# A change to a kernel

A Trainium2 kernel in raw Bass. Each change is traced through the code before it is run; then its result is given, and at the end why.

## The inputs

The reference program's inputs, by name, type and shape:

~~~text
x: float32 [32, 256, 256]
ctx_1024: float32 [32, 256, 256]
g_xattn: float32 [1]
g_ffn: float32 [1]
L0_xattn_Wq: float32 [256, 1024]
L0_xattn_Wkv: float32 [256, 2048]
L0_xattn_Wout: float32 [1024, 256]
L0_xattn_bout: float32 [256]
L0_ffn_ln1_g: float32 [256]
L0_ffn_ln1_b: float32 [256]
L0_ffn_w1: float32 [1024, 256]
L0_ffn_b1: float32 [1024]
L0_ffn_ln2_g: float32 [1024]
L0_ffn_ln2_b: float32 [1024]
L0_ffn_w2: float32 [256, 1024]
L0_ffn_b2: float32 [256]
~~~

## The kernel

This version passes the check below. Parts that the changes do not touch are left out, as marked.

~~~python
from contextlib import ExitStack
import concourse.bass as bass
from concourse import mybir
F32 = mybir.dt.float32
BF16 = mybir.dt.bfloat16
F16 = mybir.dt.float16
ALU = mybir.AluOpType
ACT = mybir.ActivationFunctionType
AX = mybir.AxisListType
P = 128
D = 256
H = 1024
KD = D // P
KH = H // P
T = 4
TOKENS = 32 * 256
S = TOKENS // (P * T)
LN_EPS = 1e-5
QEPS = 1e-5
QMAX = 127.0
ROUND = 1.5 * 2.0 ** 23
TINY = 2.0 ** -24
NPART = 3
NPROD = NPART * NPART
VEC = 4 * H // P
KINDS = 6
ROWS = 64
SETS = 6
def wait(engine, sem, value):
    if value > 0:
        engine.wait_ge(sem, value)
def live(k):
    return 0 <= k < S
def block_kernel(nc, x, ctx_in, g_x, g_f, Wkv, Wout, bout, ln1_g, ln1_b, w1, b1, ln2_g, ln2_b, w2, b2,
# ... lines 35 to 40 left out
    with stack:
        def sb(name, shape, dt=F32):
            return stack.enter_context(nc.sbuf_tensor(name, shape, dt))
        def sem(name):
            return stack.enter_context(nc.semaphore(name))
# ... lines 46 to 53 left out
        w2T = sb("w2T", [P, KH, D], F16)
# ... lines 55 to 58 left out
        deq = sb("deq", [P, 2])
        deq_inv = sb("deq_inv", [P, 2])
# ... lines 61 to 67 left out
        b2_rows = sb("b2_rows", [P, 2 * D], BF16)
        b1_rows = sb("b1_rows", [P, 2, H], BF16)
# ... lines 70 to 73 left out
        x1 = sb("x1", [P, SETS, T, D])
        res = sb("res", [P, 2, T, D])
        h1 = sb("h1", [P, T, D])
# ... lines 77 to 79 left out
        junk = sb("junk", [P, 2, H], BF16)
        y = sb("y", [P, 2, T, H])
        q2 = sb("q2", [P, T, H], F16)
        q2T = sb("q2T", [P, T, KH, P], F16)
        bn = sb("bn", [P, T, 6])
        gap1 = sb("gap1", [P, T])
        mean1 = sb("mean1", [P, T])
        usum = sb("usum", [P, T])
# ... lines 88 to 107 stand in the diff
        wv_raw, wout_raw = lend(u, 0, KD), lend(u, 1, KH)
        w1_raw, w2_raw = lend(y[:, 1, :, :], 0, KH), lend(y[:, 1, :, :], 1, KD)
        wvT = lend(y[:, 0, :, :], 0, KH)
        slot_a, slot_b, slot_c = [stack.enter_context(nc.psum_tensor(n, [P, 1024], F32))
                                  for n in ("slot_a", "slot_b", "slot_c")]
        bank_q = stack.enter_context(nc.psum_tensor("bank_q", [P, 512], F32))
        bank_f = stack.enter_context(nc.psum_tensor("bank_f", [P, 512], F32))
        parts_q = parts[:, :, 0:KINDS * NPROD].rearrange("p t (q j) -> p t q j", q=KINDS)
        stat_t = stat[:, :, :].rearrange("p q t -> p t q")
        wv_in, wout_in, w1_in, w2_in = sem("wv_in"), sem("wout_in"), sem("w1_in"), sem("w2_in")
        gates_in, vec_in = sem("gates_in"), sem("vec_in")
        g1_in, g2_in = sem("g1_in"), sem("g2_in")
        parts_out, rows_in, bout_in = sem("parts_out"), sem("rows_in"), sem("bout_in")
        consts, rows_zero, vec_zero = sem("consts"), sem("rows_zero"), sem("vec_zero")
        wv_turned, wv_copied = sem("wv_turned"), sem("wv_copied")
        wvo_done, wvo_copied = sem("wvo_done"), sem("wvo_copied")
        tanh_done = sem("tanh_done")
        prep = sem("prep")
        vec_split = sem("vec_split")
        wabs_done, wsum_done = sem("wabs_done"), sem("wsum_done")
        wscaled = sem("wscaled")
        wround_steps, wround_done = sem("wround_steps"), sem("wround_done")
        wT_done, wT_copied = sem("wT_done"), sem("wT_copied")
        x_loaded = [sem("x_loaded0"), sem("x_loaded1")]
        c_loaded = [sem("c_loaded0"), sem("c_loaded1")]
        stored = [sem("stored0"), sem("stored1")]
        q1T_in = sem("q1T_in")
        q2T_in = [sem(f"q2T_in{t}") for t in range(T)]
        ctxT_done, ctxT_copied = sem("ctxT_done"), sem("ctxT_copied")
        attn_done, x1_done = sem("attn_done"), sem("x1_done")
        bn_done, join_steps, var1_done = sem("bn_done"), sem("join_steps"), sem("var1_done")
        var2_done, rstd_done, std_done = sem("var2_done"), sem("rstd_done"), sem("std_done")
# ... lines 140 to 159 stand in the diff
        block = stack.enter_context(nc.Block())
        @block.sync
        def _(sp):
# ... lines 163 to 165 left out
            def load_x(k):
                wait(sp, x1_done, 2 * (k - 1))
                sp.dma_start(x_in[:, k % 2, :], x_v[k]).then_inc(x_loaded[k % 2], 16)
            def turn_first(k):
                wait(sp, q1_done, k + 1)
                wait(sp, hid_done, T * k)
                sp.dma_start_transpose(q1T[:, :, :], q1[:, :, :].rearrange("p t d -> p (t d)")) \
                    .then_inc(q1T_in, 16)
            def turn_second(k, t):
                wait(sp, q2_done, T * k + t + 1)
                wait(sp, ffn_done, T * (k - 1) + t + 1)
                sp.dma_start_transpose(q2T[:, t, :, :], q2[:, t, :]).then_inc(q2T_in[t], 16)
            def store(k, h):
                cols = slice(h * T * D // 2, (h + 1) * T * D // 2)
                wait(sp, final_done, T * k + 2 * h + 2)
# ... lines 181 to 228 left out
            sp.wait_ge(stored[0], 16 * S)
            sp.wait_ge(stored[1], 16 * S)
        @block.gpsimd
        def _(pool):
            nc.gpsimd.memset(vec[:, :], 0.0).then_inc(vec_zero, 1)
            nc.gpsimd.memset(ident_f[:, :], 0.0).then_inc(consts, 1)
            nc.gpsimd.memset(ones_f[:, :], 1.0).then_inc(consts, 1)
            pool.wait_ge(consts, 2)
            nc.gpsimd.affine_select(out=ident_f[:, :], in_=ident_f[:, :], compare_op=ALU.not_equal,
                                    fill=1.0, base=0, pattern=[[-1, P]], channel_multiplier=1) \
                .then_inc(consts, 1)
            pool.wait_ge(consts, 3)
            nc.gpsimd.tensor_copy(ident_b[:, :], ident_f[:, :]).then_inc(consts, 1)
            nc.gpsimd.memset(ones_b[:, :], 1.0).then_inc(consts, 1)
            nc.gpsimd.memset(bout_rows[:, :], 0.0).then_inc(rows_zero, 1)
            nc.gpsimd.memset(half_neg[:, :, :], -0.5).then_inc(consts, 1)
# ... lines 245 to 261 stand in the diff
                def gain_first(k):
                    wait(pool, x1_done, 2 * k + 2)
                    wait(pool, q1_done, k)
                    nc.gpsimd.tensor_tensor(
                        h1[:, :, :], x1[:, k % SETS, :, :],
                        g1_bc[:, :].unsqueeze(1).to_broadcast([P, T, D]), ALU.mult) \
                        .then_inc(gain1_done, 1)
                def gain(k, t):
                    wait(pool, q2_done, T * (k - 2) + t + 1)
# ... lines 271 to 278 stand in the diff
                        two = slice(2 * h, 2 * h + 2)
                        pool.wait_ge(x1_done, h + 1)
                        op = nc.gpsimd.tensor_tensor(
                            h1[:, two, :], x1[:, 0, two, :],
                            g1_bc[:, :].unsqueeze(1).to_broadcast([P, 2, D]), ALU.mult)
                    op.then_inc(gain1_done, 1)
# ... lines 285 to 300 stand in the diff
                body(i)
        @block.scalar
        def _(act):
            act.wait_ge(vec_zero, 1)
            at = 0
            for v in (b1, ln2_g, ln2_b, bout, ln1_g, ln1_b, b2):
                act.dma_start(vec[at:at + v.shape[0] // VEC, :],
                              v.rearrange("(p n) -> p n", n=VEC)).then_inc(vec_in, 16)
                at += v.shape[0] // VEC
            act.dma_start(tg[:, 0:1], g_x.rearrange("(a n) -> a n", a=1).to_broadcast([P, 1])) \
                .then_inc(gates_in, 16)
            act.dma_start(tg[:, 1:2], g_f.rearrange("(a n) -> a n", a=1).to_broadcast([P, 1])) \
                .then_inc(gates_in, 16)
            for n, slot in enumerate((slot_a, slot_b)):
                act.wait_ge(wv_turned, n + 1)
                nc.scalar.copy(wvT[:, 4 * n:4 * n + 4, :].rearrange("p k d -> p (k d)"), slot[:, :]) \
                    .then_inc(wv_copied, 1)
# ... lines 318 to 324 stand in the diff
                half = slice(512 * h, 512 * (h + 1))
                wait(act, ctxT_done, 2 * k + h + 1)
                wait(act, attn_done, 2 * (k - 1) + h + 1)
                nc.scalar.copy(ctxT[:, half], bank_q[:, :]).then_inc(ctxT_copied, 1)
            take_context(0, 0)
            take_context(0, 1)
            act.wait_ge(wvo_done, 1)
            nc.scalar.copy(wvo[:, :, :].rearrange("p k d -> p (k d)"), slot_c[:, 0:KD * D]) \
                .then_inc(wvo_copied, 1)
            def weight_copy(w, n):
                dst = w1T[:, n, :] if w == 0 else \
                    w2T[:, 4 * n:4 * n + 4, :].rearrange("p k d -> p (k d)")
                act.wait_ge(wT_done, 2 * w + n + 1)
                nc.scalar.activation(dst, (slot_a, slot_b)[n][:, :], ACT.Copy, bias=-ROUND) \
                    .then_inc(wT_copied, 1)
# ... lines 340 to 363 stand in the diff
                    wait(act, gain2_done, T * (i - 1) + t + 1)
# ... lines 365 to 371 stand in the diff
                    wait(act, square_done, T * i + t - 1)
                    nc.scalar.activation(junk[:, t % 2, :], u[:, t, :], ACT.Square, scale=-float(H),
                                         bias=usum[:, t:t + 1], accum_out=usq[:, t:t + 1]) \
                        .then_inc(square_done, 1)
# ... lines 376 to 392 left out
                if i == 0:
                    take_context(2, 0)
                    take_rows()
# ... lines 396 to 409 stand in the diff
                if live(i + 3) and i > 0:
                    take_context(i + 3, 0)
                if live(i):
                    gelu(1)
                    square(1)
                    gelu(2)
# ... lines 416 to 426 stand in the diff
        def _(dve):
            dve.wait_ge(vec_in, 16 * 7)
            nc.vector.tensor_copy(vec_parts[:, 0, :], vec[:, :]).then_inc(prep, 1)
            dve.wait_ge(prep, 1)
            nc.vector.tensor_tensor(vec_rest[:, :], vec[:, :], vec_parts[:, 0, :], ALU.subtract) \
# ... lines 432 to 435 left out
            nc.vector.tensor_tensor(vec_rest[:, :], vec_rest[:, :], vec_parts[:, 1, :],
                                    ALU.subtract).then_inc(prep, 1)
# ... lines 438 to 441 left out
            def sum_weights(w):
                dve.wait_ge((w1_in, w2_in)[w], 16)
                nc.vector.tensor_reduce(wsum[:, w:w + 1], raw(w), AX.X, ALU.add,
                                        apply_absolute_value=True).then_inc(wabs_done, 1)
            def scale_weights(w):
                one = slice(w, w + 1)
                base = 4 + 2 * w
# ... lines 449 to 451 left out
                dve.wait_ge(prep, base + 1)
                nc.vector.reciprocal(wscale[:, one], wmean[:, one]).then_inc(prep, 1)
                dve.wait_ge(prep, base + 2)
# ... lines 455 to 460 left out
                nc.vector.tensor_scalar(deq_inv[:, one], wscale[:, one], QMAX * TINY, None, ALU.mult) \
                    .then_inc(wscaled, 1)
            def round_weights(w, n):
                if n == 0:
                    dve.wait_ge(prep, 6 + 2 * w)
                    nc.vector.tensor_scalar(raw(w), raw(w), wscale[:, w:w + 1], ROUND, ALU.mult,
                                            ALU.add).then_inc(wround_steps, 1)
                else:
                    dve.wait_ge(wround_steps, w + 1)
# ... lines 470 to 502 stand in the diff
                        wait(dve, x_loaded[k % 2], 16 * (k // 2 + 1))
                    nc.vector.scalar_tensor_tensor(
                        out=x1[:, k % SETS, 2 * h:2 * h + 2, :].rearrange("p t d -> p (t d)"),
                        in0=attention_bank(k, h), scalar=tg[:, 0:1],
                        in1=x_in[:, k % 2, 512 * h:512 * (h + 1)], op0=ALU.mult, op1=ALU.add) \
                        .then_inc(x1_done, 1)
                def statistics(k, t):
                    if t % 2 == 0:
                        wait(dve, x1_done, 2 * k + t // 2 + 1)
                        wait(dve, join_steps, 3 * k)
# ... lines 513 to 515 left out
                def join(k, n):
                    if n == 0:
                        wait(dve, bn_done, k + 1)
                        wait(dve, std_done, i + 2)
                        wait(dve, split_steps, split_count(i))
                        nc.vector.tensor_tensor(mean1[:, :], bn[:, :, 1], bn[:, :, 4], ALU.add)
                        nc.vector.tensor_tensor(gap1[:, :], bn[:, :, 1], bn[:, :, 4], ALU.subtract)
                        nc.vector.tensor_tensor(var[:, 0, :], bn[:, :, 2], bn[:, :, 5], ALU.add) \
                            .then_inc(join_steps, 1)
                    elif n == 1:
                        wait(dve, join_steps, 3 * k + 1)
                        nc.vector.tensor_scalar(stat[:, 0, :], mean1[:, :], -0.5, None, ALU.mult)
                        nc.vector.tensor_tensor(gap1[:, :], gap1[:, :], gap1[:, :], ALU.mult) \
                            .then_inc(join_steps, 1)
                    elif n == 2:
                        wait(dve, join_steps, 3 * k + 2)
                        nc.vector.scalar_tensor_tensor(
                            out=var[:, 0, :], in0=gap1[:, :], scalar=D / 4.0, in1=var[:, 0, :],
                            op0=ALU.mult, op1=ALU.add).then_inc(join_steps, 1)
                    else:
                        wait(dve, join_steps, 3 * k + 3)
                        nc.vector.tensor_scalar(var[:, 0, :], var[:, 0, :], (1.0 + LN_EPS) / D,
                                                LN_EPS * LN_EPS, ALU.mult, ALU.add) \
                            .then_inc(var1_done, 1)
                def shift_first(k):
                    wait(dve, gain1_done, k + 1)
                    wait(dve, shift1_done, k + 1)
# ... lines 543 to 577 stand in the diff
                    wait(dve, gain2_done, T * k + t + 1)
# ... lines 579 to 620 stand in the diff
                    if t == 0:
# ... lines 622 to 628 stand in the diff
                    scale_weights(0)
                    round_weights(0, 0)
# ... lines 631 to 634 left out
                if i == -2:
# ... lines 636 to 642 left out
                        join(0, n)
                    scale_weights(1)
# ... lines 645 to 660 stand in the diff
                    for n in range(4):
# ... lines 662 to 673 stand in the diff
                    residual(2, 1)
                    statistics(2, 2)
# ... lines 676 to 748 stand in the diff
                    for k in range(KD):
                        turned = nc.tensor.transpose(
                            slot[:, m * D + k * P:m * D + (k + 1) * P],
                            wv_raw[:, k, (4 * n + m) * P:(4 * n + m + 1) * P], ident_f[:, :])
                turned.then_inc(wv_turned, 1)
# ... lines 754 to 760 stand in the diff
                    c = h * T * KD // 2 + b
                    turned = nc.tensor.transpose(bank_q[:, b * P:(b + 1) * P],
                                                 c_in[:, k % 2, c * P:(c + 1) * P],
                                                 ident_f[:, :])
                turned.then_inc(ctxT_done, 1)
            turn_context(0, 0)
# ... lines 767 to 778 left out
            def turn_weights(w, n):
# ... lines 780 to 782 left out
                slot = (slot_a, slot_b)[n]
# ... lines 784 to 789 left out
            turn_context(0, 1)
            sum_weights(0)
            combine(1).then_inc(wvo_done, 1)
            def body(i):
                def attention(k, h):
# ... lines 795 to 801 stand in the diff
                        acc = attention_bank(k, h)[:, (t % 2) * D:(t % 2 + 1) * D]
                        nc.tensor.matmul(acc, ones_b[:, :], bout_rows[:, :], start=True, stop=False)
                        for j in range(KD):
                            b = t * KD + j
                            product = nc.tensor.matmul(acc, ctxT[:, b * P:(b + 1) * P], wvo[:, j, :],
                                                       start=False, stop=(j == KD - 1))
                    product.then_inc(attn_done, 1)
                def turn_rows():
                    wait(pe, split_steps, split_count(i))
                    wait(pe, h1_done, min(i + 1, S))
                    wait(pe, y_done, T * (i - 1))
                    for a in range(2):
                        turned = nc.tensor.transpose(
                            slot_c[:, a * P // 2:(a + 1) * P // 2].bitcast(BF16),
                            parts[:, 2 * a:2 * a + 2, :].rearrange("p t r -> p (t r)"),
                            ident_b[:, :])
                    turned.then_inc(rows_done, 1)
                def correction(k, t):
# ... lines 820 to 826 stand in the diff
                def shift_first(k):
# ... lines 828 to 834 stand in the diff
                    slot = (slot_a, slot_b)[t % 2]
# ... lines 836 to 863 stand in the diff
                    attention(0, 0)
                    attention(0, 1)
                    sum_weights(1)
                    return
                if i == -2:
                    turn_context(1, 0)
# ... lines 870 to 873 left out
                if i == -1:
# ... lines 875 to 878 left out
                    pe.wait_ge(wscaled, 2)
# ... lines 880 to 885 left out
                if i == 0:
                    turn_rows()
                    pe.wait_ge(wT_copied, 4)
                    hidden(0)
                    shift_first(1)
                    hidden(1)
                    attention(2, 0)
                    attention(2, 1)
                    hidden(2)
                    turn_context(3, 0)
# ... lines 896 to 910 stand in the diff
                    correction(i - 1, 1)
                if live(i):
                    hidden(1)
                if live(i - 1):
# ... lines 915 to 934 stand in the diff
        'L0_ffn_ln1_g', 'L0_ffn_ln1_b', 'L0_ffn_w1', 'L0_ffn_b1', 'L0_ffn_ln2_g', 'L0_ffn_ln2_b',
        'L0_ffn_w2', 'L0_ffn_b2']
def kernel(**inputs):
# ... lines 938 to 948 left out
    shape = inputs['x'].shape
# ... lines 950 to 953 left out
~~~

## The check

Each version is built for the chip and then run in the instruction-level simulator with its race detector on. The run must end, and the outputs must be finite and agree with the reference within bounds. A version can fail by a data race, a semaphore race, a deadlock, NaN or inf, wrong values, a read of memory that it has not written, or a refusal by the build. The simulator fills memory that was never written with NaN and refuses most reads of bytes that still belong to an earlier tile.

## Change 1, to the kernel above

~~~diff
--- before.py
+++ after.py
@@ -88,20 +88,15 @@
         usq = sb("usq", [P, T])
         var = sb("var", [P, 2, T])
         rstd = sb("rstd", [P, 2, 2, T])
-        amax1 = sb("amax1", [P, T])
-        amax1_g = sb("amax1_g", [P, T])
-        amax1_inv = sb("amax1_inv", [P, T])
-        s1 = sb("s1", [P, T])
-        d1 = sb("d1", [P, 2, T])
-        amax2 = sb("amax2", [P, T])
-        amax2_g = sb("amax2_g", [P, T])
-        amax2_inv = sb("amax2_inv", [P, T])
-        s2 = sb("s2", [P, T])
-        d2 = sb("d2", [P, 2, T])
+        amax = sb("amax", [P, 2, T])
+        amax_g = sb("amax_g", [P, 2, T])
+        amax_inv = sb("amax_inv", [P, 2, T])
+        scale = sb("scale", [P, 2, T])
+        d12 = sb("d12", [P, 2, 2, T])
         stat = sb("stat", [P, KINDS, T])
         rest = sb("rest", [P, T, KINDS])
         parts = sb("parts", [P, T, ROWS], BF16)
-        rows = sb("rows", [P, 2, P], BF16)
+        rows = sb("rows", [P, 2, 2, P], BF16)
         def lend(buffer, half, blocks):
             return buffer[:, 2 * half:2 * half + 2, :].rearrange("p t n -> p (t n)") \
                 .rearrange("p (k n) -> p k n", k=blocks)
@@ -140,20 +135,22 @@
         split_steps = sem("split_steps")
         rows_done, rows_copied = sem("rows_done"), sem("rows_copied")
         gain1_done, shift1_done, h1_done = sem("gain1_done"), sem("shift1_done"), sem("h1_done")
-        first_steps, first_ready = sem("first_steps"), sem("first_ready")
+        amax1_done = sem("amax1_done")
+        scale_steps, scales_ready = sem("scale_steps"), sem("scales_ready")
         q1_done = sem("q1_done")
         hid_done, gelu_done, square_done = sem("hid_done"), sem("gelu_done"), sem("square_done")
         gain2_done, corr_done, y_done = sem("gain2_done"), sem("corr_done"), sem("y_done")
         amax2_done = sem("amax2_done")
-        second_steps, second_ready = sem("second_steps"), sem("second_ready")
         q2_done = sem("q2_done")
         ffn_done, final_done = sem("ffn_done"), sem("final_done")
         def attention_bank(k, h):
-            if h == 1 and k < 3:
+            if h == 0:
+                return bank_q[:, :]
+            if k < 3:
                 return slot_c[:, 512:1024] if k == 0 else bank_f[:, :]
-            return bank_q[:, :]
-        def second_count(k, pair):
-            return k + 1 if k < S - 1 else k + 1 + pair
+            return slot_b[:, 0:512]
+        def scales_after(i):
+            return i + 2 if i < S else S + 3
         bodies = range(-3, S + 2)
         def split_count(i):
             return 5 * (i + 2)
@@ -245,17 +242,18 @@
             nc.gpsimd.memset(parts[:, :, :], 0.0).then_inc(consts, 1)
             nc.gpsimd.memset(stat[:, :, :], 0.0).then_inc(consts, 1)
             nc.gpsimd.memset(var[:, :, :], 1.0).then_inc(consts, 1)
+            nc.gpsimd.memset(amax[:, :, :], 1.0).then_inc(consts, 1)
             nc.gpsimd.memset(ln1_rows[:, :].bitcast(F32), 0.0).then_inc(rows_zero, 1)
             nc.gpsimd.memset(b2_rows[:, :].bitcast(F32), 0.0).then_inc(rows_zero, 1)
             nc.gpsimd.memset(b1_rows[:, :, :].bitcast(F32), 0.0).then_inc(rows_zero, 1)
             nc.gpsimd.memset(ln2_rows[:, :, :].bitcast(F32), 0.0).then_inc(rows_zero, 1)
-            pool.wait_ge(consts, 9)
+            pool.wait_ge(consts, 10)
             def body(i):
                 def root(j):
                     wait(pool, var1_done, min(j + 2, S))
                     wait(pool, var2_done, j)
-                    wait(pool, first_ready, min(j, S))
-                    wait(pool, second_ready, j - 2)
+                    wait(pool, std_done, j + 1)
+                    wait(pool, scales_ready, scales_after(j - 2))
                     nc.gpsimd.tensor_tensor(rstd[:, j % 2, :, :], var[:, :, :], half_neg[:, :, :],
                                             ALU.pow) \
                         .then_inc(rstd_done, 1)
@@ -271,8 +269,42 @@
                     wait(pool, gelu_done, T * k + t + 1)
                     nc.gpsimd.tensor_tensor(y[:, k % 2, t, :], u[:, t, :], g2_bc[:, :],
                                             ALU.mult).then_inc(gain2_done, 1)
+                def variance(k):
+                    wait(pool, square_done, T * k + T)
+                    wait(pool, std_done, i + 2)
+                    wait(pool, split_steps, split_count(i))
+                    nc.gpsimd.tensor_scalar(stat[:, 2, :], usum[:, :], -1.0 / H, None, ALU.mult)
+                    nc.gpsimd.tensor_scalar(var[:, 1, :], usq[:, :], 1.0 / float(H) ** 3, LN_EPS,
+                                            ALU.mult, ALU.add).then_inc(var2_done, 1)
+                def deviations():
+                    wait(pool, rstd_done, i + 2)
+                    wait(pool, split_steps, split_count(i - 1))
+                    nc.gpsimd.tensor_tensor(stat[:, 1:4:2, :], var[:, :, :], rstd[:, i % 2, :, :],
+                                            ALU.mult).then_inc(std_done, 1)
+                def split(n):
+                    shape = [P, T, KINDS, NPART]
+                    if n == 0:
+                        wait(pool, std_done, min(i + 2, S + 2))
+                        wait(pool, join_steps, 3 * min(i + 2, S))
+                        wait(pool, scales_ready, scales_after(i - 1))
+                        wait(pool, rows_done, i + 1)
+                    else:
+                        wait(pool, split_steps, split_count(i - 1) + n)
+                    if n % 2 == 0:
+                        value = (stat_t, rest[:, :, :], rest[:, :, :])[n // 2]
+                        op = nc.gpsimd.tensor_copy(
+                            parts_q[:, :, :, 3 * (n // 2):3 * (n // 2) + 3],
+                            value.unsqueeze(3).to_broadcast(shape))
+                    else:
+                        value = (stat_t, rest[:, :, :])[n // 2]
+                        op = nc.gpsimd.tensor_tensor(rest[:, :, :], value,
+                                                     parts_q[:, :, :, 3 * (n // 2)], ALU.subtract)
+                    op.then_inc(split_steps, 1)
                 if -1 <= i <= S:
-                    wait(pool, split_steps, split_count(i))
+                    deviations()
+                if -1 <= i <= S + 1:
+                    for n in range(5):
+                        split(n)
                 if i == -2:
                     pool.wait_ge(g1_in, 16)
                     for h in range(2):
@@ -285,16 +317,14 @@
                 if i == 0:
                     pool.wait_ge(g2_in, 16)
                 if live(i - 1):
-                    if i > 1:
-                        gain(i - 1, 2)
                     gain(i - 1, 3)
                 if live(i + 1) and i > -1:
                     gain_first(i + 1)
                 if live(i):
                     gain(i, 0)
                     gain(i, 1)
-                if i == 0:
-                    gain(0, 2)
+                    gain(i, 2)
+                    variance(i)
                 if -1 <= i + 1 <= S:
                     root(i + 1)
             for i in bodies:
@@ -318,7 +348,7 @@
             act.wait_ge(vec_split, 1)
             act.dma_start(parts_dram[:, :].rearrange("j (p n) -> p j n", p=P), vec_parts[:, :, :]) \
                 .then_inc(parts_out, 16)
-            act.wait_ge(consts, 9)
+            act.wait_ge(consts, 10)
             act.wait_ge(gates_in, 32)
             nc.scalar.activation(tg[:, :], tg[:, :], ACT.Tanh).then_inc(tanh_done, 1)
             def take_context(k, h):
@@ -340,24 +370,24 @@
             def body(i):
                 def quantise_first(k, t):
                     if t == 0:
-                        wait(act, first_ready, k + 1)
+                        wait(act, scales_ready, scales_after(k - 1))
                         wait(act, q1T_in, 16 * k)
                     op = nc.scalar.activation(q1[:, t, :], h1[:, t, :], ACT.Copy,
-                                              scale=s1[:, t:t + 1])
+                                              scale=scale[:, 0, t:t + 1])
                     if t == T - 1:
                         op.then_inc(q1_done, 1)
                 def quantise(k, t):
-                    wait(act, second_ready, second_count(k, t // 2))
+                    wait(act, scales_ready, k + 3 + (t // 2 if k == S - 1 else 0))
                     wait(act, q2T_in[t], 16 * k)
                     nc.scalar.activation(q2[:, t, :], y[:, k % 2, t, :], ACT.Copy,
-                                         scale=s2[:, t:t + 1]).then_inc(q2_done, 1)
+                                         scale=scale[:, 1, t:t + 1]).then_inc(q2_done, 1)
                 def take_rows():
                     wait(act, rows_done, i + 2)
-                    wait(act, shift1_done, min(i + 1, S))
-                    wait(act, corr_done, T * (i - 1))
-                    wait(act, hid_done, T * min(i, S))
-                    wait(act, ffn_done, T * (i - 2))
-                    nc.scalar.copy(rows[:, :, :].rearrange("p a n -> p (a n)"),
+                    wait(act, shift1_done, i)
+                    wait(act, corr_done, T * (i - 2))
+                    wait(act, hid_done, T * (i - 1))
+                    wait(act, ffn_done, T * (i - 3))
+                    nc.scalar.copy(rows[:, i % 2, :, :].rearrange("p a n -> p (a n)"),
                                    slot_c[:, 0:P].bitcast(BF16)).then_inc(rows_copied, 1)
                 def gelu(t):
                     wait(act, hid_done, T * i + t + 1)
@@ -365,7 +395,7 @@
                     if t == 0:
                         wait(act, var2_done, i)
                     nc.scalar.activation(u[:, t, :], (slot_a, slot_b)[t % 2][:, :], ACT.Gelu,
-                                         scale=d1[:, i % 2, t:t + 1], accum_out=usum[:, t:t + 1]) \
+                                         scale=d12[:, (i - 1) % 2, 0, t:t + 1], accum_out=usum[:, t:t + 1]) \
                         .then_inc(gelu_done, 1)
                 def square(t):
                     wait(act, gelu_done, T * i + t + 1)
@@ -396,14 +426,16 @@
                     take_context(2, 1)
                 if live(i - 2):
                     quantise(i - 2, 0)
+                    if i == S + 1:
+                        quantise(i - 2, 1)
+                        quantise(i - 2, 2)
+                        quantise(i - 2, 3)
+                if i > 0:
+                    take_rows()
+                if live(i - 2) and i <= S:
                     quantise(i - 2, 1)
-                if 0 < i <= S:
-                    take_rows()
-                if live(i - 2):
                     quantise(i - 2, 2)
                     quantise(i - 2, 3)
-                if i == S + 1:
-                    take_rows()
                 if live(i):
                     gelu(0)
                     square(0)
@@ -416,11 +448,13 @@
                     square(2)
                 if i == 0:
                     take_context(3, 0)
+                if live(i + 3) and i > 0:
+                    take_context(i + 3, 1)
                 if live(i):
                     gelu(3)
                     square(3)
-                if live(i + 3) and i > -3:
-                    take_context(i + 3, 1)
+                if i == 0:
+                    take_context(3, 1)
             for i in bodies:
                 body(i)
         @block.vector
@@ -470,33 +504,6 @@
                     nc.vector.tensor_scalar(raw(w), raw(w), ROUND + 1.0, ROUND - 1.0, ALU.min,
                                             ALU.max).then_inc(wround_done, 1)
             def body(i):
-                def deviations():
-                    wait(dve, rstd_done, i + 2)
-                    wait(dve, split_steps, split_count(i - 1))
-                    nc.vector.tensor_tensor(stat[:, 1:4:2, :], var[:, :, :], rstd[:, i % 2, :, :],
-                                            ALU.mult) \
-                        .then_inc(std_done, 1)
-                def split(n):
-                    shape = [P, T, KINDS, NPART]
-                    if n == 0:
-                        wait(dve, std_done, min(i + 2, S + 2))
-                        wait(dve, join_steps, 3 * min(i + 2, S))
-                        wait(dve, first_ready, min(i + 1, S))
-                        wait(dve, second_ready, second_count(i - 2, 1))
-                        wait(dve, var2_done, min(i, S))
-                        wait(dve, rows_done, i + 1)
-                    else:
-                        wait(dve, split_steps, split_count(i - 1) + n)
-                    if n % 2 == 0:
-                        value = (stat_t, rest[:, :, :], rest[:, :, :])[n // 2]
-                        op = nc.vector.tensor_copy(
-                            parts_q[:, :, :, 3 * (n // 2):3 * (n // 2) + 3],
-                            value.unsqueeze(3).to_broadcast(shape))
-                    else:
-                        value = (stat_t, rest[:, :, :])[n // 2]
-                        op = nc.vector.tensor_tensor(rest[:, :, :], value,
-                                                     parts_q[:, :, :, 3 * (n // 2)], ALU.subtract)
-                    op.then_inc(split_steps, 1)
                 def residual(k, h):
                     wait(dve, attn_done, 2 * k + h + 1)
                     if h == 0:
@@ -543,35 +550,10 @@
                     nc.vector.tensor_tensor(h1[:, :, :].rearrange("p t d -> p (t d)"),
                                             h1[:, :, :].rearrange("p t d -> p (t d)"),
                                             slot_c[:, :], ALU.add).then_inc(h1_done, 1)
-                def first(k, n):
-                    if n == 0:
-                        wait(dve, h1_done, k + 1)
-                        nc.vector.tensor_reduce(amax1[:, :], h1[:, :, :], AX.X, ALU.max,
-                                                apply_absolute_value=True).then_inc(first_steps, 1)
-                    elif n == 1:
-                        wait(dve, first_steps, 4 * k + 1)
-                        nc.vector.tensor_tensor(amax1_g[:, :], amax1[:, :], rstd[:, i % 2, 0, :],
-                                                ALU.mult).then_inc(first_steps, 1)
-                    elif n == 2:
-                        wait(dve, first_steps, 4 * k + 2)
-                        nc.vector.tensor_scalar(amax1_g[:, :], amax1_g[:, :], QEPS, None, ALU.max) \
-                            .then_inc(first_steps, 1)
-                    elif n == 3:
-                        wait(dve, first_steps, 4 * k + 3)
-                        nc.vector.reciprocal(amax1_inv[:, :], amax1_g[:, :]).then_inc(first_steps, 1)
-                    else:
-                        wait(dve, first_steps, 4 * k + 4)
-                        wait(dve, gelu_done, T * (k - 1))
-                        wait(dve, q1_done, k)
-                        if k == 0:
-                            dve.wait_ge(wscaled, 1)
-                        nc.vector.tensor_scalar(stat[:, 4, :], amax1_inv[:, :], deq_inv[:, 0:1], None,
-                                                ALU.mult)
-                        nc.vector.tensor_scalar(d1[:, k % 2, :], amax1_g[:, :], deq[:, 0:1], None,
-                                                ALU.mult)
-                        nc.vector.scalar_tensor_tensor(
-                            out=s1[:, :], in0=amax1_inv[:, :], scalar=QMAX * TINY,
-                            in1=rstd[:, i % 2, 0, :], op0=ALU.mult, op1=ALU.mult).then_inc(first_ready, 1)
+                def first_max(k):
+                    wait(dve, h1_done, k + 1)
+                    nc.vector.tensor_reduce(amax[:, 0, :], h1[:, :, :], AX.X, ALU.max,
+                                            apply_absolute_value=True).then_inc(amax1_done, 1)
                 def row(k, t):
                     line = y[:, k % 2, t, :]
                     wait(dve, corr_done, T * k + t + 1)
@@ -579,42 +561,38 @@
                     nc.vector.tensor_tensor(line, line, slot_c[:, :], ALU.add).then_inc(y_done, 1)
                 def row_max(k, t):
                     wait(dve, y_done, T * k + t + 1)
-                    nc.vector.tensor_reduce(amax2[:, t:t + 1], y[:, k % 2, t, :], AX.X, ALU.max,
+                    nc.vector.tensor_reduce(amax[:, 1, t:t + 1], y[:, k % 2, t, :], AX.X, ALU.max,
                                             apply_absolute_value=True).then_inc(amax2_done, 1)
-                def second(k, n, those=slice(0, T)):
-                    base = 4 * (k + those.start // 2)
-                    if n == 0:
-                        wait(dve, amax2_done, T * k + those.stop)
-                        nc.vector.tensor_tensor(amax2_g[:, those], amax2[:, those],
-                                                rstd[:, i % 2, 1, those], ALU.mult).then_inc(second_steps, 1)
-                    elif n == 1:
-                        wait(dve, second_steps, base + 1)
-                        nc.vector.tensor_scalar(amax2_g[:, those], amax2_g[:, those], QEPS, None,
-                                                ALU.max).then_inc(second_steps, 1)
-                    elif n == 2:
-                        wait(dve, second_steps, base + 2)
-                        if k == 0:
-                            dve.wait_ge(wscaled, 2)
-                        nc.vector.reciprocal(amax2_inv[:, those], amax2_g[:, those]) \
-                            .then_inc(second_steps, 1)
-                        nc.vector.tensor_scalar(d2[:, k % 2, those], amax2_g[:, those], deq[:, 1:2],
-                                                None, ALU.mult).then_inc(second_steps, 1)
-                    else:
-                        wait(dve, second_steps, base + 4)
-                        wait(dve, q2_done, T * (k - 1) + those.stop)
-                        nc.vector.tensor_scalar(stat[:, 5, those], amax2_inv[:, those],
-                                                deq_inv[:, 1:2], None, ALU.mult)
-                        nc.vector.scalar_tensor_tensor(
-                            out=s2[:, those], in0=amax2_inv[:, those], scalar=QMAX * TINY,
-                            in1=rstd[:, i % 2, 1, those], op0=ALU.mult, op1=ALU.mult) \
-                            .then_inc(second_ready, 1)
-                def variance(k):
-                    wait(dve, square_done, T * k + T)
-                    wait(dve, std_done, i + 2)
+                def scales(kinds=slice(0, 2), those=slice(0, T)):
+                    shape = [P, kinds.stop - kinds.start, those.stop - those.start]
+                    base = 3 * (i + 1 + (those.start > 0))
+                    one = (slice(None), kinds, those)
+                    power = rstd[:, i % 2, kinds, those]
+                    if kinds.start == 0:
+                        wait(dve, amax1_done, i + 2)
+                    wait(dve, amax2_done, T * (i - 1) + those.stop)
+                    wait(dve, rstd_done, i + 2)
                     wait(dve, split_steps, split_count(i))
-                    nc.vector.tensor_scalar(stat[:, 2, :], usum[:, :], -1.0 / H, None, ALU.mult)
-                    nc.vector.tensor_scalar(var[:, 1, :], usq[:, :], 1.0 / float(H) ** 3, LN_EPS,
-                                            ALU.mult, ALU.add).then_inc(var2_done, 1)
+                    nc.vector.tensor_tensor(amax_g[one], amax[one], power, ALU.mult) \
+                        .then_inc(scale_steps, 1)
+                    wait(dve, scale_steps, base + 1)
+                    nc.vector.tensor_scalar(amax_g[one], amax_g[one], QEPS, None, ALU.max) \
+                        .then_inc(scale_steps, 1)
+                    wait(dve, scale_steps, base + 2)
+                    nc.vector.reciprocal(amax_inv[one], amax_g[one]).then_inc(scale_steps, 1)
+                    wait(dve, gelu_done, T * i)
+                    nc.vector.tensor_tensor(d12[:, i % 2, kinds, those], amax_g[one],
+                                            deq[:, kinds].unsqueeze(2).to_broadcast(shape), ALU.mult)
+                    wait(dve, scale_steps, base + 3)
+                    wait(dve, q1_done, min(i + 1, S))
+                    wait(dve, q2_done, T * (i - 2) + those.stop)
+                    nc.vector.tensor_tensor(stat[:, kinds.start + 4:kinds.stop + 4, those],
+                                            amax_inv[one],
+                                            deq_inv[:, kinds].unsqueeze(2).to_broadcast(shape),
+                                            ALU.mult)
+                    nc.vector.scalar_tensor_tensor(
+                        out=scale[one], in0=amax_inv[one], scalar=QMAX * TINY, in1=power,
+                        op0=ALU.mult, op1=ALU.mult).then_inc(scales_ready, 1)
                 def final(k, t):
                     if t % 2 == 0:
                         wait(dve, ffn_done, T * k + t + 2)
@@ -622,7 +600,7 @@
                         wait(dve, stored[k % 2], 32 * (k // 2))
                     nc.vector.scalar_tensor_tensor(
                         out=res[:, k % 2, t, :], in0=bank_f[:, D * (t % 2):D * (t % 2 + 1)],
-                        scalar=d2[:, k % 2, t:t + 1], in1=x1[:, k % SETS, t, :], op0=ALU.mult,
+                        scalar=d12[:, (k + 1) % 2, 1, t:t + 1], in1=x1[:, k % SETS, t, :], op0=ALU.mult,
                         op1=ALU.add).then_inc(final_done, 1)
                 if i == -3:
                     sum_weights(0)
@@ -645,16 +623,14 @@
                     round_weights(1, 0)
                     return
                 if i == -1:
-                    deviations()
-                    for n in range(5):
-                        split(n)
                     residual(1, 0)
                     statistics(1, 0)
                     statistics(1, 1)
                     round_weights(1, 1)
                     shift_first(0)
-                    for n in range(5):
-                        first(0, n)
+                    first_max(0)
+                    dve.wait_ge(wscaled, 2)
+                    scales()
                     residual(1, 1)
                     statistics(1, 2)
                     statistics(1, 3)
@@ -662,12 +638,9 @@
                         join(1, n)
                     return
                 if i == 0:
-                    deviations()
-                    for n in range(5):
-                        split(n)
                     shift_first(1)
-                    for n in range(5):
-                        first(1, n)
+                    first_max(1)
+                    scales()
                     residual(2, 0)
                     statistics(2, 0)
                     statistics(2, 1)
@@ -676,73 +649,55 @@
                     statistics(2, 3)
                     for n in range(4):
                         join(2, n)
-                    variance(0)
-                    return
-                splitting = i <= S + 1
-                if i <= S:
-                    deviations()
-                if splitting:
-                    split(0)
+                    return
                 if live(i + 2):
                     residual(i + 2, 0)
-                if splitting:
-                    split(1)
-                if live(i + 2):
                     statistics(i + 2, 0)
-                if splitting:
-                    split(2)
-                if live(i + 2):
                     statistics(i + 2, 1)
-                if splitting:
-                    split(3)
-                if live(i - 3):
-                    final(i - 3, 2)
-                if splitting:
-                    split(4)
-                if live(i - 3):
-                    final(i - 3, 3)
-                if live(i + 2):
                     residual(i + 2, 1)
                     statistics(i + 2, 2)
                     statistics(i + 2, 3)
+                if i == S + 2:
+                    final(i - 3, 2)
+                    final(i - 3, 3)
                 if live(i - 1):
                     row(i - 1, 0)
                     row_max(i - 1, 0)
+                    if live(i - 3):
+                        final(i - 3, 2)
+                        final(i - 3, 3)
                     row(i - 1, 1)
                     row_max(i - 1, 1)
                     if i == S:
-                        for n in range(4):
-                            second(i - 1, n, slice(0, 2))
+                        scales(slice(1, 2), slice(0, 2))
                     row(i - 1, 2)
                     row_max(i - 1, 2)
-                if live(i - 1):
                     row(i - 1, 3)
                     row_max(i - 1, 3)
+                if i == S + 1:
+                    final(i - 3, 2)
+                    final(i - 3, 3)
                 if live(i - 2):
                     final(i - 2, 0)
                     final(i - 2, 1)
                 if live(i + 1):
                     shift_first(i + 1)
-                for n in range(4):
-                    if live(i + 2):
+                if live(i + 2):
+                    for n in range(4):
                         join(i + 2, n)
-                if live(i):
-                    variance(i)
                 if live(i + 1):
-                    first(i + 1, 0)
-                for n in range(4):
-                    if i == S:
-                        second(i - 1, n, slice(2, 4))
-                    elif live(i - 1):
-                        second(i - 1, n)
-                    if live(i + 1):
-                        first(i + 1, n + 1)
+                    first_max(i + 1)
+                    scales()
+                if i == S - 1:
+                    scales(slice(1, 2))
+                if i == S:
+                    scales(slice(1, 2), slice(2, 4))
             for i in bodies:
                 body(i)
             body(S + 2)
         @block.tensor
         def _(pe):
-            pe.wait_ge(consts, 9)
+            pe.wait_ge(consts, 10)
             pe.wait_ge(wv_in, 16)
             for n, slot in enumerate((slot_a, slot_b)):
                 for m in range(4):
@@ -754,7 +709,7 @@
             def turn_context(k, h):
                 if h == 0:
                     wait(pe, c_loaded[k % 2], 16 * (k // 2 + 1))
-                    wait(pe, x1_done, 2 * k)
+                    wait(pe, x1_done, 2 * k - 1)
                 else:
                     wait(pe, ctxT_copied, 2 * k + 1)
                 for b in range(T * KD // 2):
@@ -795,7 +750,7 @@
                     if h == 0:
                         wait(pe, ctxT_copied, 2 * k + 2)
                     elif k > 2:
-                        wait(pe, x1_done, 2 * k + 1)
+                        wait(pe, gelu_done, T * (k - 2))
                     else:
                         wait(pe, x1_done, 2 * k)
                     for t in (2 * h, 2 * h + 1):
@@ -820,7 +775,7 @@
                     wait(pe, rows_copied, k + 3)
                     wait(pe, y_done, T * k + t)
                     for n in range(2):
-                        terms = nc.tensor.matmul(slot_c[:, 512 * n:512 * (n + 1)], rows[:, t // 2, :],
+                        terms = nc.tensor.matmul(slot_c[:, 512 * n:512 * (n + 1)], rows[:, (k + 1) % 2, t // 2, :],
                                                  ln2_rows[:, t % 2, 512 * n:512 * (n + 1)],
                                                  start=True, stop=True)
                     terms.then_inc(corr_done, 1)
@@ -828,7 +783,7 @@
                     wait(pe, rows_copied, k + 1)
                     wait(pe, y_done, T * (k - 1))
                     for a in range(2):
-                        terms = nc.tensor.matmul(slot_c[:, 512 * a:512 * (a + 1)], rows[:, a, :],
+                        terms = nc.tensor.matmul(slot_c[:, 512 * a:512 * (a + 1)], rows[:, (k - 1) % 2, a, :],
                                                  ln1_rows[:, :], start=True, stop=True)
                     terms.then_inc(shift1_done, 1)
                 def hidden(t):
@@ -836,28 +791,29 @@
                     if t == 0:
                         wait(pe, q1T_in, 16 * (i + 1))
                         wait(pe, rows_copied, i + 2)
+                    if t == 1 and i > 0:
+                        wait(pe, x1_done, 2 * min(i + 3, S))
                     wait(pe, gelu_done, T * i + t - 1)
                     for n in range(2):
                         half = slice(512 * n, 512 * (n + 1))
-                        nc.tensor.matmul(slot[:, half], rows[:, t // 2, :], b1_rows[:, t % 2, half],
-                                         start=True, stop=False)
+                        nc.tensor.matmul(slot[:, half], rows[:, i % 2, t // 2, :],
+                                         b1_rows[:, t % 2, half], start=True, stop=False)
                         for k in range(KD):
                             product = nc.tensor.matmul(slot[:, half], q1T[:, t * KD + k, :],
                                                        w1T[:, k, half], start=False,
                                                        stop=(k == KD - 1))
                     product.then_inc(hid_done, 1)
-                def second_product(k, pair):
-                    wait(pe, final_done, T * k + 2 * pair)
-                    for t in (2 * pair, 2 * pair + 1):
-                        acc = bank_f[:, (t % 2) * D:(t % 2 + 1) * D]
-                        wait(pe, q2T_in[t], 16 * (k + 1))
-                        for j in range(KH):
-                            nc.tensor.matmul(acc, q2T[:, t, j, :], w2T[:, j, :], start=(j == 0),
-                                             stop=False)
-                        wait(pe, rows_copied, k + 4)
-                        nc.tensor.matmul(acc, rows[:, pair, :],
-                                         b2_rows[:, (t % 2) * D:(t % 2 + 1) * D], start=False,
-                                         stop=True).then_inc(ffn_done, 1)
+                def second_product(k, t):
+                    acc = bank_f[:, D * (t % 2):D * (t % 2 + 1)]
+                    wait(pe, final_done, T * k + 2 * (t // 2))
+                    wait(pe, q2T_in[t], 16 * (k + 1))
+                    for j in range(KH):
+                        nc.tensor.matmul(acc, q2T[:, t, j, :], w2T[:, j, :], start=(j == 0),
+                                         stop=False)
+                    wait(pe, rows_copied, k + 4)
+                    nc.tensor.matmul(acc, rows[:, k % 2, t // 2, :],
+                                     b2_rows[:, D * (t % 2):D * (t % 2 + 1)], start=False,
+                                     stop=True).then_inc(ffn_done, 1)
                 if i == -3:
                     pe.wait_ge(wvo_copied, 1)
                     pe.wait_ge(bout_in, 16)
@@ -896,15 +852,18 @@
                     hidden(3)
                     turn_context(3, 1)
                     attention(3, 0)
-                    return
-                if live(i + 2):
-                    attention(i + 2, 1)
+                    attention(3, 1)
+                    return
+                if live(i + 3):
+                    turn_context(i + 3, 0)
                 if i <= S + 1:
                     turn_rows()
+                if live(i - 3):
+                    second_product(i - 3, 2)
                 if live(i - 1):
                     correction(i - 1, 0)
-                if live(i + 3) and i > -3:
-                    turn_context(i + 3, 0)
+                if live(i - 3):
+                    second_product(i - 3, 3)
                 if live(i):
                     hidden(0)
                 if live(i - 1):
@@ -915,20 +874,23 @@
                     correction(i - 1, 2)
                 if live(i):
                     hidden(2)
+                if live(i + 3):
+                    turn_context(i + 3, 1)
                 if live(i - 1):
                     correction(i - 1, 3)
+                if live(i):
+                    hidden(3)
                 if live(i - 2):
                     second_product(i - 2, 0)
-                if live(i):
-                    hidden(3)
+                    second_product(i - 2, 1)
+                if i == S + 1:
+                    second_product(i - 2, 2)
+                    second_product(i - 2, 3)
                 if live(i + 1):
                     shift_first(i + 1)
-                if live(i + 3) and i > -3:
-                    turn_context(i + 3, 1)
-                if live(i - 2):
-                    second_product(i - 2, 1)
                 if live(i + 3):
                     attention(i + 3, 0)
+                    attention(i + 3, 1)
             for i in bodies:
                 body(i)
 _INS = ['x', 'ctx_1024', 'g_xattn', 'g_ffn', 'L0_xattn_Wkv', 'L0_xattn_Wout', 'L0_xattn_bout',
~~~

### Trace

1. Hunks in the diff's order. S = 8192/(128·4) = 16, `bodies = range(-3, S + 2)` runs -3..17.
 - Buffers: `amax1`/`amax2` and kin merge into `amax`, `amax_g`, `amax_inv`, `scale`, `d12`; `rows` gains a two-deep dimension.
 - Semaphores: `first_*`/`second_*` become `amax1_done`, `scale_steps`, `scales_ready`; `attention_bank` moves h=1, k≥3 to `slot_b[:, 0:512]`; `scales_after` is new.
 - Pool: memset of `amax`, `consts` to 10, `root` waits altered; `variance`, `deviations`, `split` arrive from Vector; `gain` order altered.
 - Scalar: `quantise_first`, `quantise`, `take_rows` (waits, rows index, call sites), gelu's scale, `take_context` order.
 - Vector: `first`/`second` become `first_max` and `scales`; `final` reads `d12`; body order altered.
 - PE: `turn_context` and `attention` waits, rows indices, `hidden(1)` wait, `second_product` per t, body order.

2. Does `scales_ready` count as its readers expect? `scales()` runs once at i=-1, 0, and at 1..14 under `live(i + 1)`, giving i+2. At i=15 `scales(slice(1, 2))` gives 17. At i=16 two half calls give 18 and 19. `scales_after(i)` returns i+2 below 16, else 19. `quantise(15, t)` waits 18 for pair 0 and 19 for pair 1. The counts agree.
 `base = 3 * (i + 1 + (those.start > 0))`: 0 at i=-1, 48 at i=15, 51 and 54 at i=16, three increments each. These agree too.

3. Are the merged buffers initialised and indexed consistently? At i=-1 `scales()` reads `amax[:, 1, :]` before any `row_max`; the Pool memset to 1.0 wrote it, and `wait(dve, split_steps, split_count(i))` = 5 follows Pool's `wait_ge(consts, 10)`. `deq` for both weights is covered by `dve.wait_ge(wscaled, 2)`.
 `d12[:, i % 2, ...]` is written in body i for batch i+1 (kind 0) and batch i-1 (kind 1). `gelu` of batch i reads `(i - 1) % 2`, and `final(k)` reads `(k + 1) % 2`. Both match. Overwriting kind 0 waits `gelu_done, T * i`; kind 1's earlier readers `final(i-3, ...)` come before on the same queue, and the waits on `scale_steps` in `scales` cover them. `scale` is protected by `q1_done, min(i + 1, S)` and `q2_done, T * (i - 2) + those.stop`.

4. Does the move to Pool break an order? `stat`, `var`, `rstd`, `rest`, `parts` are SBUF, so Pool may reach them; the Trainium skill's PSUM page forbids only PSUM to that engine. The GPSIMD page warns that consecutive Pool instructions do not synchronise its cores, but each operation here stays within its partitions. Also `split(n)` waits `split_count(i - 1) + n` on its own increments. `split(0)` dropped `var2_done`; `root(i + 1)` waits `var2_done, j`, and `deviations` in the next body waits `rstd_done`, so the write of `stat[:, 2, :]` is ordered before the split.
 `root(j)` overwrites `rstd[:, j % 2]`; its readers from j-2 are closed by `std_done, j + 1` and `scales_after(j - 2)`.

5. Could `slot_b` be written while still in use? `attention(k, 1)`, k=i+3, waits `gelu_done, T * (k - 2)` = 4(i+1), after gelu(3) of batch i. Body i's `hidden(1)` waits `x1_done, 2 * min(i + 3, S)`, after `residual(i+2, 1)` read the bank. In body 0, `attention(3, 1)` waits 4 gelus. The Trainium skill's PSUM page makes two engines on one bank and quadrant an error; these waits separate them.
 `bank_q`: `turn_context(k, 0)` waits `x1_done, 2 * k - 1`, precisely the residual that read `attention(k-1, 0)`.
 `bank_f`: `second_product(k, t)` waits `final_done, T * k + 2 * (t // 2)` and `final` waits for both halves of a pair. No overlap results.

6. Are the two `rows` slots right? `take_rows` of body i writes `rows[:, i % 2]`. `hidden(i)` uses i%2; `correction(k)`, k=i-1, uses (k+1)%2 = i%2; `shift_first(k)`, k=i+1, uses (k-1)%2 = i%2; `second_product(k)` needs body k+2, slot k%2. All match.
 The overwritten slot is body i-2's, read by `shift_first(i-1)`, `correction(i-3)`, `hidden(i-2)` and `second_product(i-4)`. The waits `shift1_done, i`, `corr_done, T * (i - 2)`, `hid_done, T * (i - 1)`, `ffn_done, T * (i - 3)` name those readers.

7. Can those four values always be reached? The old waits carried caps: `min(i + 1, S)` and `T * min(i, S)`. The new calls run under `if i > 0: take_rows()`, so i = 1..17.
 - i=1: shift1 1, hid 0. Reachable.
 - i=8: shift1 8, corr 24, hid 28, ffn 20. Reachable.
 - i=16: shift1 16, corr 56, hid 60, ffn 52. Reachable.
 - i=17: corr 60 of 64, hid 64 of 64, ffn 56 of 64, and shift1 17.
 `terms.then_inc(shift1_done, 1)` fires once per `shift_first(k)`. PE issues k=1 in body 0, then `if live(i + 1): shift_first(i + 1)` for i=1..14, thus k=2..15; at i=15, k=16 is not live. The k=0 call lies in unprinted lines of body -1, but Vector's `wait(dve, shift1_done, k + 1)` pairs one increment with each batch. The total is 16 = S. The value 17 is never reached.

8. What follows from that wait? Scalar's body 17 issues `quantise(15, 0)` to `quantise(15, 3)` and then stops in `take_rows`, before its copy. `rows_copied` stays at 18. PE's `second_product(15, 0)` in body 17 waits `rows_copied, k + 4` = 19 and stops. Vector's `final(15, 0)` waits `ffn_done` 62, which never comes; the store of batch 15 waits on `final_done`, and SP's closing `sp.wait_ge(stored[0], 16 * S)` and `stored[1]` cannot finish. Every schedule meets this.

9. Does another cycle appear earlier? In body i, `scales` waits for `quantise(i-2, 3)`, which is behind `take_rows`, which needs `rows_done` from `turn_rows`, which needs Pool's split, which needs `scales` of body i-1. That chain moves backwards in bodies. `final(i-3, 2)` needs `second_product(i-3, 3)`, which PE issues before `correction(i-1, 1)`, the first PE item needing `row(i-1, 0)`. No loop closes. SP's body order is left out and cannot be judged.

10. Weighing. The buffers, banks and counts of bodies -3..16 close on printed waits, so no race or wrong value is expected there. In the last body Scalar waits for `shift1_done` to reach 17 while only 16 increments are paired with batches. That is certain and independent of timing. The forecast is a hang at the end of the run.

Verdict before the run: it deadlocks (chance of passing: 3 in 100).

### Result

The version deadlocked.

~~~text
DeadlockException: Deadlock detected!
simulate(): machine quiescent with 7 timeline(s) still parked — deadlock:
  Core 0: ACT is stuck at I-2054 (EventSemaphore, just before kernel.py:390): shift1_done (Sem153) is 16 and must be >= 17. Everything found on this core that adds to it has run; PE I-5215 (Matmult, kernel.py:786) is the last in program order.
  Core 0: PE is stuck at I-5425 (Matmult, kernel.py:814): rows_copied (Sem151) is 18 and must be >= 19. ACT I-2056 (TensorCopy, kernel.py:390) would add 1, but comes 2 instructions after I-2054, where ACT is stuck.
  Core 0: PL is stuck at I-5476 (EventSemaphore, just after kernel.py:295): barrier_Pool_Activation_PE_DVE_SP_gather (Sem96) is 0 and must be >= 4. ACT I-5467 (Drain, just after kernel.py:390) would add 1, but comes 4 instructions after I-2054, where ACT is stuck; 3 more instructions would add to it.
  Core 0: DVE is stuck at I-3306 (EventSemaphore, just before kernel.py:601): ffn_done (Sem167) is 60 and must be >= 62. PE I-5425 (Matmult, kernel.py:814) would add 1, but PE is stuck at it; 3 more instructions would add to it.
  Core 0: SP is stuck at I-429 (DMACopy, kernel.py:178): final_done (Sem168) is 60 and must be >= 62. DVE I-3307 (TensorScalarPtr, kernel.py:601) would add 1, but comes 1 instruction after I-3306, where DVE is stuck; 3 more instructions would add to it.
~~~

## Trying a fix

Step 7 found this fault. ACT's line has `shift1_done` at 16 against 17, the uncapped `i` in `take_rows` of body 17; PE, DVE and SP queue behind it. The message lists five of seven parked timelines. The wait needs its cap `S`; the other three counts stay reachable.

~~~diff
--- before.py
+++ after.py
@@ -384,5 +384,5 @@
                 def take_rows():
                     wait(act, rows_done, i + 2)
-                    wait(act, shift1_done, i)
+                    wait(act, shift1_done, min(i, S))
                     wait(act, corr_done, T * (i - 2))
                     wait(act, hid_done, T * (i - 1))
~~~

Body 17 now waits for 16, which is reached, so `rows_copied` gets to 19 and the last four `second_product` calls can run. Bodies 1 to 16 keep their counts. The overwritten slot is still guarded: `hid_done` 64, `corr_done` 60 and `ffn_done` 56 cover its readers, and no `shift_first(16)` exists. What remains is a fault hidden in the tail, such as `final(15, 2)` or the last stores, whose SP order is not printed. Chance of passing: 92 in 100.

The patched version passed the check.

The pass confirms the cap: with the one wait changed, the run ends and the values are right, so the drain counts past that wait are reached too. The patched version was not run on a chip. The patch cures the fault: for `i` up to 16 the wait is unchanged, and only body 17 waits for less. It gives up no overlap and no part of the change, and no other printed wait in `take_rows` asks for more than its total.

## Why change 1 failed

The rule that decides the case is that a wait for at least a count must not exceed the total of the increments. It comes from the code and the message. Before the change, `min(i + 1, S)` kept this wait within the total.

At i = 17 the reader that the uncapped wait named was `shift_first(16)`, which does not exist; the capped wait still covers every `shift_first` that runs. The Trainium skill's page on debugging hangs lists unsatisfiable semaphore waits as a cause of hangs, so a chip would hang too (not run).

The trace in hindsight. Steps 7 and 8 decided the case, and they hold. Step 7's count of the k = 0 call rested on left-out lines, inferred from Vector's `wait(dve, shift1_done, k + 1)`; the message's count settles it. Step 9 left SP's body order open. The patched version differs in this wait alone and passed, so the check found no other deadlock or race in it.

To carry over. When a wait in a software-pipelined loop is rewritten for a deeper buffer, evaluate it at the last drain iteration and compare it with the total number of increments, above all where a `min(..., S)` cap was dropped.
